# A change to a kernel

A Trainium2 kernel in raw Bass. Each change is traced through the code before it is run; then its result is given, and at the end why.

## The inputs

From the reference program:

~~~python
kernel_name = 'mk_adj_preln_d1_adj_r2_5d5061'
_drawn_inputs = setup_inputs
def setup_inputs(seed: int=0):
    np.random.seed(seed)
    _w = jnp.asarray
    def _rec_inputs():
        import jax
        import jax.numpy as jnp
        _gk = jax.random.key(seed)
        x = -0.0005207 + 1.001 * jax.random.normal(jax.random.fold_in(_gk, 1), (8, 1024, 128), jnp.float32)
        _a = jax.random.bernoulli(jax.random.fold_in(_gk, 2), 0.00195312, (8, 1024, 1024))
        _a = jnp.logical_or(_a, jnp.swapaxes(_a, -1, -2))
        _a = jnp.logical_or(_a, jnp.eye(1024, dtype=bool))
        adj = _a.astype(jnp.int32)
        return (x, adj)
    x, adj = _rec_inputs()
    def _L0_gnn_setup():
        import jax, jax.numpy as jnp
        import numpy as np
        B, N, IN_F, OUT_F, H, NUM_EDGE_TYPES = (16, 256, 128, 128, 8, 50)
        HEAD_DIM = OUT_F // H
        LN_EPS = 1e-05
        key = jax.random.key(seed)
        ks = jax.random.split(key, 8)
        x = jax.random.normal(ks[0], (B, N, IN_F), dtype=jnp.float32)
        adj = jax.random.randint(ks[1], (B, N, N), 0, 2, dtype=jnp.int32)
        edge_types = jax.random.randint(ks[2], (B, N, N), 0, NUM_EDGE_TYPES, dtype=jnp.int32)
        W = jax.random.normal(ks[3], (IN_F, OUT_F), dtype=jnp.float32) / np.sqrt(IN_F)
        a1 = jax.random.normal(ks[4], (HEAD_DIM,), dtype=jnp.float32) / np.sqrt(HEAD_DIM)
        a2 = jax.random.normal(ks[5], (HEAD_DIM,), dtype=jnp.float32) / np.sqrt(HEAD_DIM)
        edge_emb = jax.random.normal(ks[6], (NUM_EDGE_TYPES, H), dtype=jnp.float32) * 0.02
        edge_emb = edge_emb.at[0].set(0.0)
        ln_gamma = jnp.ones((OUT_F,), dtype=jnp.float32)
        ln_beta = jnp.zeros((OUT_F,), dtype=jnp.float32)
        return {'x': x, 'adj': adj, 'edge_types': edge_types, 'W': W, 'a1': a1, 'a2': a2, 'edge_emb': edge_emb, 'ln_gamma': ln_gamma, 'ln_beta': ln_beta}
    _L0_gnn_all = _L0_gnn_setup()
    _L0_gnn_in = {k: v for k, v in _L0_gnn_all.items() if k in ('W', 'a1', 'a2', 'edge_emb', 'ln_gamma', 'ln_beta')}
    del _L0_gnn_all
    return {'x': x, 'adj': adj, 'L0_gnn_W': _L0_gnn_in['W'], 'L0_gnn_a1': _L0_gnn_in['a1'], 'L0_gnn_a2': _L0_gnn_in['a2'], 'L0_gnn_edge_emb': _L0_gnn_in['edge_emb'], 'L0_gnn_ln_gamma': _L0_gnn_in['ln_gamma'], 'L0_gnn_ln_beta': _L0_gnn_in['ln_beta']}
def setup_inputs(seed=0):
    import zlib
    import numpy as np
    out = dict(_drawn_inputs(seed))
    spreads = {'L0_gnn_ln_gamma': (1.0, 0.2), 'L0_gnn_ln_beta': (0.0, 0.1)}
    factors = {'L0_gnn_edge_emb': 32.15}
    for name, (base, spread) in spreads.items():
        noise = np.random.default_rng([zlib.crc32(name.encode()), seed]).standard_normal(out[name].shape)
        drawn = base * np.exp(spread * noise) if base else spread * noise
        out[name] = jnp.asarray(drawn.astype(out[name].dtype))
    for name, factor in factors.items():
        out[name] = (out[name] * factor).astype(out[name].dtype)
    return out
~~~

## The kernel

This version passes the check below.

~~~python
import numpy as np
import concourse.bass as bass
from concourse import mybir
from contextlib import ExitStack
F32 = mybir.dt.float32
BF16 = mybir.dt.bfloat16
FP8 = mybir.dt.float8e4
U32 = mybir.dt.uint32
U8 = mybir.dt.uint8
ALU = mybir.AluOpType
ACT = mybir.ActivationFunctionType
AX = mybir.AxisListType
def gat_block(nc, x, adj, W, a1, a2, edge_emb, gamma, beta, out):
    Bn, N, F = x.shape
    H = edge_emb.shape[1]
    DH = F // H
    P = 128
    T = N // P
    R = 4
    K = T // R
    V = DH + 1
    C = 2 * V
    PARTS = 3
    CP = PARTS * C
    PITCH = 128
    BANK = 512
    NG = 4
    SLOPE = 0.2
    EPS = 1e-5
    BIG = float(2 ** 60)
    RHO_CAP = 100.0
    FIRST = [3, 1, 2, 2, 2, 2, 1, 1]
    MID = [1, 1, 1, 1, 0, 1, 0, 1]
    LAST = [1, 1, 2, 2, 2, 2, 2, 2]
    assert LAST[:2] == MID[:2]
    def dve_tiles(b):
        return (FIRST if b == 0 else LAST if b == Bn - 1 else MID) if isinstance(b, int) else MID
    def act_tiles(b):
        return [T - u for u in dve_tiles(b)]
    def count(tiles, b, h):
        if isinstance(b, int) and b == 0:
            return sum(tiles(0)[:h + 1])
        return sum(tiles(0)) + (b - 1) * sum(tiles(1)) + sum(tiles(b)[:h + 1])
    s1_rows = nc.dram_tensor("s1_rows", (2, H, N), F32, kind="Internal").ap()
    ctx = ExitStack()
    with ctx:
        def sb(name, shape, dt):
            return ctx.enter_context(nc.sbuf_tensor(name, shape, dt))
        def pb(name, shape, dt):
            return ctx.enter_context(nc.psum_tensor(name, shape, dt))
        def sem(name):
            return ctx.enter_context(nc.semaphore(name))
        ident = sb("ident", [P, P], F32)
        ones = sb("ones", [H, P], F32)
        minus_half = sb("minus_half", [P, T], F32)
        w_sb = sb("w_sb", [P, F], F32)
        a12 = sb("a12", [P, 2, DH], F32)
        wa_prod = sb("wa_prod", [P, 2, F], F32)
        w_s = sb("w_s", [P, 2 * H], F32)
        edge = sb("edge", [P, H], F32)
        gam = sb("gam", [P, F], F32)
        bet = sb("bet", [P, F], F32)
        x_ln = sb("x_ln", [P, T, F], F32)
        x_res = sb("x_res", [P, T, F], F32)
        stats = sb("stats", [P, T, 6], F32)
        mv = sb("mv", [P, T, 2], F32)
        var = sb("var", [P, T], F32)
        rs = sb("rs", [P, T], F32)
        xn = sb("xn", [P, T, F], F32)
        hT = sb("hT", [P, N], F32)
        hsum = sb("hsum", [P, 1], F32)
        hsum_rep = sb("hsum_rep", [P, P], F32)
        sn = sb("sn", [P, T, 2 * H], F32)
        thr = [sb(f"thr{p}", [P, T, H], F32) for p in range(2)]
        bigs2 = [sb(f"bigs2{p}", [P, T, H], F32) for p in range(2)]
        wsum = [sb(f"wsum{p}", [P, H, V], F32) for p in range(2)]
        sT = sb("sT", [H, N], F32)
        tmax = sb("tmax", [P, H], F32)
        smax = sb("smax", [H, 1], F32)
        smax_diag = sb("smax_diag", [H, H], F32)
        m_bc = sb("m_bc", [P, H], F32)
        expo = sb("expo", [P, 3, T, H], F32)
        bd = sb("bd", [P, 2, T, H], F32)
        rho = [sb(f"rho{p}", [P, T, H], F32) for p in range(2)]
        s1bc = sb("s1bc", [P, H, N], F32)
        xp = [sb(f"xp{p}", [P, T, H, PARTS, C], F32) for p in range(2)]
        adj8 = sb("adj8", [P, T, N], U8)
        mask = [sb(f"mask{p}", [P, K, N], U32) for p in range(2)]
        g = sb("g", [P, NG, K, N], U32)
        sumg = [sb(f"sumg{p}", [P, T, H, C], F32) for p in range(2)]
        summ = [sb(f"summ{p}", [P, T, H * V], F32) for p in range(2)]
        lone = sb("lone", [P, T], F32)
        num = sb("num", [P, T * H, V], F32)
        rden = sb("rden", [P, T * H], F32)
        agg = sb("agg", [P, T, F], F32)
        stats2 = sb("stats2", [P, T, 6], F32)
        mv2 = sb("mv2", [P, T, 2], F32)
        var2 = sb("var2", [P, T], F32)
        rs2 = sb("rs2", [P, T], F32)
        e_out = sb("e_out", [P, T, F], F32)
        acc = [pb(f"acc{q}", [P, T, PITCH], F32) for q in range(2)]
        mps = pb("mps", [P, 2, BANK], F32)
        fps = pb("fps", [P, 2 * BANK], F32)
        mps_flat = mps[:, :, :].rearrange("p a c -> p (a c)")
        g8 = g[:, :, :, :].bitcast(FP8).rearrange("p n k (i r) -> p n k i r", r=R)
        mask8 = [m[:, :, :].bitcast(FP8).rearrange("p k (i r) -> p k i r", r=R) for m in mask]
        xp16 = [q[:, :, :, :, :].bitcast(BF16).rearrange("p t h a (c w) -> p t h a c w", w=2)[:, :, :, :, :, 1]
                for q in xp]
        adj_w = adj8[:, :, :].bitcast(F32)
        const_ld = sem("const_ld")
        x_ln_ld = sem("x_ln_ld")
        x_res_ld = sem("x_res_ld")
        adj_ld = sem("adj_ld")
        s1_st = sem("s1_st")
        s1bc_ld = [sem(f"s1bc_ld{q}") for q in range(H // 2)]
        out_st = sem("out_st")
        ident_zero = sem("ident_zero")
        consts = sem("consts")
        waits_met = sem("waits_met")
        ws_prod = sem("ws_prod")
        ws_done = sem("ws_done")
        ln_stats = sem("ln_stats")
        ln_mv = sem("ln_mv")
        ln_var = sem("ln_var")
        ln_rs = sem("ln_rs")
        ln_done = sem("ln_done")
        hT_ps = sem("hT_ps")
        hT_done = sem("hT_done")
        hrep_done = sem("hrep_done")
        s_ps = sem("s_ps")
        sT_ps = sem("sT_ps")
        s1_kept = sem("s1_kept")
        s2_kept = sem("s2_kept")
        thr_done = sem("thr_done")
        wsum_done = sem("wsum_done")
        tmax_done = sem("tmax_done")
        tmax_ps = sem("tmax_ps")
        sT_done = sem("sT_done")
        smax_done = sem("smax_done")
        diag_done = sem("diag_done")
        m_ps = sem("m_ps")
        m_done = sem("m_done")
        expo_step = sem("expo_step")
        exp_done = sem("exp_done")
        wh_ps = sem("wh_ps")
        values_done = sem("values_done")
        rest1 = sem("rest1")
        xp_done = sem("xp_done")
        mask_ps = sem("mask_ps")
        mask_done = sem("mask_done")
        gen_act = sem("gen_act")
        gen_dve = sem("gen_dve")
        g_done = sem("g_done")
        acc_done = sem("acc_done")
        sumg_done = sem("sumg_done")
        mterm_ps = sem("mterm_ps")
        summ_done = sem("summ_done")
        p_sub = sem("p_sub")
        p_lone = sem("p_lone")
        p_rho = sem("p_rho")
        p_add = sem("p_add")
        p_fix = sem("p_fix")
        p_rden = sem("p_rden")
        p_agg = sem("p_agg")
        p_stats = sem("p_stats")
        p_mv = sem("p_mv")
        p_var = sem("p_var")
        p_rs = sem("p_rs")
        p_gam = sem("p_gam")
        p_z = sem("p_z")
        p_exp = sem("p_exp")
        p_y = sem("p_y")
        p_out = sem("p_out")
        def nodes(ap2d):
            return ap2d.rearrange("(k p r) f -> p k r f", k=K, p=P)
        def tiles(t):
            return t.rearrange("p (k r) f -> p k r f", k=K)
        def graph(ap, b):
            return ap[b, :, :] if isinstance(b, int) else ap[bass.ds(b, 1), :, :].rearrange("a n f -> (a n) f")
        block = ctx.enter_context(nc.Block())
        def settle(eng):
            eng.sem_inc(waits_met, 1)
        def is_zero(n):
            return isinstance(n, int) and n == 0
        def each_batch(eng, batch):
            batch(0, 0, True, False)
            with eng.Fori(0, Bn // 2 - 1) as i:
                batch(i * 2 + 1, 1, True, True)
                batch(i * 2 + 2, 0, True, True)
            batch(Bn - 1, 1, False, True)
        @block.sync
        def _(sp):
            sp.dma_start(x_ln[:, :, :].rearrange("p (k r) f -> p k r f", k=K), nodes(x[0, :, :])).then_inc(x_ln_ld, 16)
            sp.dma_start(w_sb[:, :], W).then_inc(const_ld, 16)
            for c, v in enumerate((a1, a2)):
                sp.dma_start(a12[:, c, :], v.rearrange("(a d) -> a d", a=1).broadcast_to([P, DH])).then_inc(const_ld, 16)
            sp.dma_start(edge[:, :], edge_emb[1:2, :].broadcast_to([P, H])).then_inc(const_ld, 16)
            for t_, v in ((gam, gamma), (bet, beta)):
                sp.dma_start(t_[:, :], v.rearrange("(a d) -> a d", a=1).broadcast_to([P, F])).then_inc(const_ld, 16)
            def scores_out(n, p):
                sp.wait_ge(sT_done, n + 1)
                sp.dma_start(s1_rows[p, :, :], sT[:, :]).then_inc(s1_st, 16)
                sp.wait_ge(s1_st, (n + 1) * 16)
                for q in range(H // 2):
                    if not is_zero(n):
                        sp.wait_ge(gen_act, count(act_tiles, n - 1, 2 * q + 1))
                        settle(sp)
                        sp.wait_ge(gen_dve, count(dve_tiles, n - 1, 2 * q + 1))
                        settle(sp)
                    sp.dma_start(s1bc[:, 2 * q:2 * q + 2, :],
                                 s1_rows[p:p + 1, 2 * q:2 * q + 2, :].broadcast_to([P, 2, N])).then_inc(s1bc_ld[q], 16)
            def load_x_ln(n):
                sp.wait_ge(ln_done, n)
                sp.dma_start(tiles(x_ln[:, :, :]), nodes(graph(x, n))).then_inc(x_ln_ld, 16)
            def store_out(n):
                sp.wait_ge(p_out, n + 1)
                sp.dma_start(nodes(graph(out, n)), tiles(x_res[:, :, :])).then_inc(out_st, 16)
            def load_x_res(n):
                if not is_zero(n):
                    sp.wait_ge(out_st, n * 16)
                sp.dma_start(tiles(x_res[:, :, :]), nodes(graph(x, n))).then_inc(x_res_ld, 16)
            scores_out(0, 0)
            def batch(b, p, front, post):
                if front:
                    load_x_ln(b + 1)
                    scores_out(b + 1, 1 - p)
                if post:
                    store_out(b - 1)
                load_x_res(b)
            each_batch(sp, batch)
            store_out(Bn - 1)
            sp.wait_ge(out_st, Bn * 16)
        @block.gpsimd
        def _(pool):
            pool.memset(ident[:, :], 0.0).then_inc(ident_zero, 1)
            pool.memset(ones[:, :], 1.0).then_inc(consts, 1)
            pool.memset(minus_half[:, :], -0.5).then_inc(consts, 1)
            pool.wait_ge(ident_zero, 1)
            pool.affine_select(out=ident[:, :], in_=ident[:, :], compare_op=ALU.not_equal, fill=1.0, base=0,
                               pattern=[[-1, P]], channel_multiplier=1).then_inc(consts, 1)
            for w in wsum:
                pool.memset(w[:, :, DH:V], float(N)).then_inc(consts, 1)
            def load_adj(n):
                pool.dma_start(tiles(adj8[:, :, :]), nodes(graph(adj, n))).then_inc(adj_ld, 16)
            def inverse_roots(n, var_done, var_, rs_, done):
                pool.wait_ge(var_done, n + 1)
                pool.tensor_tensor(rs_[:, :], var_[:, :], minus_half[:, :], ALU.pow).then_inc(done, 1)
            load_adj(0)
            pool.wait_ge(consts, 5)
            inverse_roots(0, ln_var, var, rs, ln_rs)
            def batch(b, p, front, post):
                if front:
                    pool.wait_ge(mask_ps, (b + 1) * K)
                    if is_zero(b):
                        pool.wait_ge(s1bc_ld[0], 16)
                    load_adj(b + 1)
                if front:
                    inverse_roots(b + 1, ln_var, var, rs, ln_rs)
                if post:
                    inverse_roots(b - 1, p_var, var2, rs2, p_rs)
            each_batch(pool, batch)
            inverse_roots(Bn - 1, p_var, var2, rs2, p_rs)
        @block.tensor
        def _(pe):
            pe.wait_ge(consts, 5)
            def mask_transpose(n, k):
                if k:
                    pe.wait_ge(mask_done, n * K + k)
                else:
                    pe.wait_ge(adj_ld, (n + 1) * 16)
                    if not is_zero(n):
                        pe.wait_ge(summ_done, n * (T // 2))
                for t in range(T):
                    last = nc.tensor.transpose(mps_flat[:, t * P:(t + 1) * P], adj_w[:, t, k * P:(k + 1) * P], ident[:, :])
                last.then_inc(mask_ps, 1)
            def h_transpose(n):
                pe.wait_ge(ln_done, n + 1)
                if not is_zero(n):
                    pe.wait_ge(values_done, n * 4)
                for t in range(T):
                    last = nc.tensor.transpose(fps[:, t * P:(t + 1) * P], xn[:, t, :], ident[:, :])
                last.then_inc(hT_ps, 1)
            def scores_by_row(n):
                pe.wait_ge(hT_done, n + 1)
                if is_zero(n):
                    pe.wait_ge(ws_done, 2)
                for c in range(N // BANK):
                    last = nc.tensor.matmul(fps[0:H, c * BANK:(c + 1) * BANK], w_s[:, 0:H], hT[:, c * BANK:(c + 1) * BANK],
                                            start=True, stop=True)
                last.then_inc(sT_ps, 1)
            def scores(n):
                pe.wait_ge(sT_done, n + 1)
                for t in range(T):
                    nc.tensor.matmul(fps[:, t * 2 * H:(t + 1) * 2 * H], hT[:, t * P:(t + 1) * P], w_s[:, :],
                                     start=True, stop=True)
                pe.wait_ge(hrep_done, n + 1)
                nc.tensor.matmul(fps[:, P:2 * P], hsum_rep[:, :], w_sb[:, :], start=True, stop=True).then_inc(s_ps, 1)
            def maxima_by_row(n):
                pe.wait_ge(tmax_done, n + 1)
                pe.wait_ge(wsum_done, n + 1)
                nc.tensor.transpose(fps[0:H, 0:P], tmax[:, :], ident[:, :]).then_inc(tmax_ps, 1)
            def largest(n):
                pe.wait_ge(diag_done, n + 1)
                nc.tensor.matmul(fps[:, 0:H], ones[:, :], smax_diag[:, :], start=True, stop=True).then_inc(m_ps, 1)
            def node_values(n):
                pe.wait_ge(m_done, n + 1)
                for t in range(T):
                    last = nc.tensor.matmul(fps[:, t * F:(t + 1) * F], hT[:, t * P:(t + 1) * P], w_sb[:, :],
                                            start=True, stop=True)
                last.then_inc(wh_ps, 1)
            def head(b, p, h):
                n = b * H + h
                pe.wait_ge(g_done, n + 1)
                if h >= 2 or not is_zero(b):
                    pe.wait_ge(sumg_done, n - 1)
                settle(pe)
                for t in range(T):
                    for j in range(T):
                        last = nc.tensor.matmul(acc[h % 2][:, t, 0:CP].rearrange("p (a c) -> p a c", a=PARTS),
                                                g8[:, h % NG, j // R, t * P:(t + 1) * P, j % R],
                                                xp16[p][:, j, h, :, :],
                                                start=(j == 0), stop=(j == T - 1))
                last.then_inc(acc_done, 1)
            def mterm(b, p, q):
                if q:
                    pe.wait_ge(summ_done, b * (T // 2) + q)
                else:
                    pe.wait_ge(mask_done, (b + 1) * K)
                settle(pe)
                for c in range(2):
                    t = 2 * q + c
                    for j in range(T):
                        last = nc.tensor.matmul(mps[:, c, 0:PARTS * H * V],
                                                mask8[p][:, j // R, t * P:(t + 1) * P, j % R],
                                                xp16[p][:, j, :, :, V:C].rearrange("p h a c -> p a h c"),
                                                start=(j == 0), stop=(j == T - 1))
                last.then_inc(mterm_ps, 1)
            mask_transpose(0, 0)
            h_transpose(0)
            scores_by_row(0)
            mask_transpose(0, 1)
            scores(0)
            maxima_by_row(0)
            largest(0)
            node_values(0)
            def batch(b, p, front, post):
                pe.wait_ge(xp_done, b + 1)
                for h in range(H):
                    head(b, p, h)
                    if front:
                        if h == 0:
                            h_transpose(b + 1)
                        elif h == 1:
                            scores_by_row(b + 1)
                        elif h == 2:
                            scores(b + 1)
                        elif h == 3:
                            maxima_by_row(b + 1)
                        elif h == 4:
                            largest(b + 1)
                            mask_transpose(b + 1, 0)
                        elif h == 5:
                            node_values(b + 1)
                        elif h == 6:
                            mask_transpose(b + 1, 1)
                    if h < T // 2:
                        mterm(b, p, h)
            each_batch(pe, batch)
        @block.scalar
        def _(act):
            def gen(b, p, h, between=None):
                n = b * H + h
                first = isinstance(b, int) and b == 0
                act.wait_ge(s1bc_ld[h // 2], (b + 1) * 16)
                if h == 0:
                    act.wait_ge(thr_done, (b + 1) * 2)
                if not (first and h < NG):
                    act.wait_ge(acc_done, n - NG + 1)
                settle(act)
                for j in range(dve_tiles(b)[h], T):
                    if between and j == T // 2:
                        between()
                        settle(act)
                    nc.scalar.activation(g8[:, h % NG, j // R, :, j % R], s1bc[:, h, :], ACT.Relu,
                                         bias=bigs2[p][:, j, h:h + 1], scale=BIG, saturate=False).then_inc(gen_act, 1)
            def h_out(n):
                act.wait_ge(hT_ps, n + 1)
                nc.scalar.activation(hT[:, :], fps[:, :], ACT.Relu, accum_out=hsum[:, :]).then_inc(hT_done, 1)
            def h_rep(n):
                act.wait_ge(hT_done, n + 1)
                nc.scalar.activation(hsum_rep[:, :], hsum[:, :].broadcast_to([P, P]), ACT.Copy).then_inc(hrep_done, 1)
            def rows_out(n):
                act.wait_ge(sT_ps, n + 1)
                if not is_zero(n):
                    act.wait_ge(s1_st, n * 16)
                nc.scalar.activation(sT[:, :], fps[0:H, :], ACT.Copy).then_inc(sT_done, 1)
            def exps(n, p):
                act.wait_ge(expo_step, (n + 1) * 4)
                nc.scalar.activation(bd[:, :, :, :], expo[:, 0:2, :, :], ACT.Exp).then_inc(exp_done, 1)
                nc.scalar.activation(rho[p][:, :, :], expo[:, 2, :, :], ACT.Exp).then_inc(exp_done, 1)
            def out_exp(n):
                act.wait_ge(p_z, (n + 1) * T)
                nc.scalar.activation(e_out[:, :, :], agg[:, :, :], ACT.Exp, bias=1.0).then_inc(p_exp, 1)
            h_out(0)
            h_rep(0)
            rows_out(0)
            exps(0, 0)
            gen(0, 0, 0)
            gen(0, 0, 1)
            def batch(b, p, front, post):
                for h in range(H):
                    step = None
                    if front and h == 1:
                        step = lambda: (h_out(b + 1), h_rep(b + 1))
                    if front and h == 2:
                        step = lambda: rows_out(b + 1)
                    if post and h == (4 if front else 5):
                        step = lambda: out_exp(b - 1)
                    if front and h == 5:
                        exps(b + 1, 1 - p)
                    if h < H - 2:
                        gen(b, p, h + 2, step)
                    elif front:
                        gen(b + 1, 1 - p, h + 2 - H, step)
            each_batch(act, batch)
            out_exp(Bn - 1)
        @block.vector
        def _(dve):
            v = nc.vector
            def gen(b, p, h):
                n = b * H + h
                first = isinstance(b, int) and b == 0
                dve.wait_ge(s1bc_ld[h // 2], (b + 1) * 16)
                if not (first and h < NG):
                    dve.wait_ge(acc_done, n - NG + 1)
                settle(dve)
                for j in range(dve_tiles(b)[h]):
                    v.tensor_scalar(g8[:, h % NG, j // R, :, j % R], s1bc[:, h, :], thr[p][:, j, h:h + 1], None,
                                    ALU.is_gt, saturate=False).then_inc(gen_dve, 1)
            def mask_g(b, p, h):
                dve.wait_ge(gen_act, count(act_tiles, b, h))
                dve.wait_ge(gen_dve, count(dve_tiles, b, h))
                if h == 0:
                    dve.wait_ge(mask_done, (b + 1) * K)
                v.tensor_tensor(g[:, h % NG, :, :], g[:, h % NG, :, :], mask[p][:, :, :], ALU.bitwise_and).then_inc(g_done, 1)
            def sum_parts(b, p, h):
                dve.wait_ge(acc_done, b * H + h + 1)
                v.tensor_reduce(sumg[p][:, :, h, :], acc[h % 2][:, :, 0:CP].rearrange("p t (a c) -> p t c a", a=PARTS),
                                axis=AX.X, op=ALU.add).then_inc(sumg_done, 1)
            def sum_mterm(b, p, q):
                dve.wait_ge(mterm_ps, b * (T // 2) + q + 1)
                v.tensor_reduce(summ[p][:, 2 * q:2 * q + 2, :],
                                mps[:, :, 0:PARTS * H * V].rearrange("p t (a c) -> p t c a", a=PARTS),
                                axis=AX.X, op=ALU.add).then_inc(summ_done, 1)
            def mask_out(n, p, k):
                dve.wait_ge(mask_ps, n * K + k + 1)
                v.tensor_scalar(mask[p][:, k, :], mps_flat.bitcast(U32), 3, None,
                                ALU.logical_shift_left).then_inc(mask_done, 1)
            def ln_in(n):
                dve.wait_ge(x_ln_ld, (n + 1) * 16)
                for t in range(T):
                    v.bn_stats(stats[:, t, :], x_ln[:, t, :]).then_inc(ln_stats, 1)
                dve.wait_ge(ln_stats, (n + 1) * T)
                settle(dve)
                for t in range(T):
                    v.bn_aggr(mv[:, t, :], stats[:, t, :]).then_inc(ln_mv, 1)
                dve.wait_ge(ln_mv, (n + 1) * T)
                v.tensor_scalar(var[:, :], mv[:, :, 1], EPS, None, ALU.add).then_inc(ln_var, 1)
            def ln_out(n):
                dve.wait_ge(ln_rs, n + 1)
                if not is_zero(n):
                    dve.wait_ge(hT_ps, n)
                for t in range(T):
                    last = v.tensor_scalar(xn[:, t, :], x_ln[:, t, :], mv[:, t, 0:1], rs[:, t:t + 1],
                                           ALU.subtract, ALU.mult)
                last.then_inc(ln_done, 1)
            def keep_scores(n, p):
                dve.wait_ge(s_ps, n + 1)
                if not (isinstance(n, int) and n < 2):
                    dve.wait_ge(p_fix, (n - 1) * T)
                s = fps[:, 0:2 * H * T].rearrange("p (t c) -> p t c", t=T)
                v.tensor_tensor(sn[:, :, H:2 * H], s[:, :, H:2 * H],
                                edge[:, :].rearrange("p (a h) -> p a h", a=1).broadcast_to([P, T, H]), ALU.add).then_inc(s2_kept, 1)
                v.tensor_copy(sn[:, :, 0:H], s[:, :, 0:H]).then_inc(s1_kept, 1)
                dve.wait_ge(s2_kept, n + 1)
                v.reduce_max(tmax[:, :], sn[:, :, H:2 * H].rearrange("p t h -> p h t"), axis=AX.X).then_inc(tmax_done, 1)
                v.tensor_copy(wsum[p][:, :, 0:DH], fps[:, P:2 * P].rearrange("p (h c) -> p h c", h=H)).then_inc(wsum_done, 1)
                v.tensor_scalar(thr[p][:, :, :], sn[:, :, H:2 * H], -1.0, None, ALU.mult).then_inc(thr_done, 1)
                v.tensor_scalar(bigs2[p][:, :, :], sn[:, :, H:2 * H], BIG, None, ALU.mult).then_inc(thr_done, 1)
            def row_max(n):
                dve.wait_ge(tmax_ps, n + 1)
                v.reduce_max(smax[:, :], fps[0:H, 0:P], axis=AX.X).then_inc(smax_done, 1)
                dve.wait_ge(smax_done, n + 1)
                v.tensor_scalar(smax_diag[:, :], ident[0:H, 0:H], smax[:, 0:1], None, ALU.mult).then_inc(diag_done, 1)
            def exponents(n):
                dve.wait_ge(m_ps, n + 1)
                v.tensor_copy(m_bc[:, :], fps[:, 0:H]).then_inc(m_done, 1)
                dve.wait_ge(m_done, n + 1)
                m = m_bc[:, :].rearrange("p (a h) -> p a h", a=1).broadcast_to([P, T, H])
                if not is_zero(n):
                    dve.wait_ge(exp_done, n * 2)
                dve.wait_ge(s1_kept, n + 1)
                v.tensor_tensor(expo[:, 0, :, :], sn[:, :, H:2 * H], m, ALU.subtract).then_inc(expo_step, 1)
                v.tensor_tensor(expo[:, 2, :, :], sn[:, :, 0:H], m, ALU.add).then_inc(expo_step, 1)
                dve.wait_ge(expo_step, n * 4 + 2)
                v.tensor_scalar(expo[:, 1, :, :], expo[:, 0, :, :], SLOPE, None, ALU.mult).then_inc(expo_step, 1)
                v.tensor_scalar(expo[:, 2, :, :], expo[:, 2, :, :], RHO_CAP, 1.0 - SLOPE, ALU.min, ALU.mult).then_inc(expo_step, 1)
            def values(n, p):
                dve.wait_ge(wh_ps, n + 1)
                dve.wait_ge(exp_done, n * 2 + 2)
                wh = fps[:, :].rearrange("p (q c) -> p q c", c=DH)
                q = xp[p][:, :, :, 0, :].rearrange("p t h c -> p (t h) c")
                for c in range(2):
                    f = bd[:, c, :, :].rearrange("p t (h a) -> p (t h) a", a=1)
                    v.tensor_tensor(q[:, :, c * V:c * V + DH], wh, f.broadcast_to([P, T * H, DH]), ALU.mult).then_inc(values_done, 1)
                    v.tensor_copy(q[:, :, c * V + DH:(c + 1) * V], f).then_inc(values_done, 1)
            def split(n, p):
                w = [xp[p][:, :, :, a, :].rearrange("p t h c -> p (t h) c") for a in range(PARTS)]
                up = [xp16[p][:, :, :, a, :].rearrange("p t h c -> p (t h) c") for a in range(PARTS)]
                dve.wait_ge(values_done, (n + 1) * 4)
                v.tensor_tensor(w[1], w[0], up[0], ALU.subtract).then_inc(rest1, 1)
                dve.wait_ge(rest1, n + 1)
                v.tensor_tensor(w[2], w[1], up[1], ALU.subtract).then_inc(xp_done, 1)
            def combine(n, p):
                dve.wait_ge(sumg_done, (n + 1) * H)
                dve.wait_ge(summ_done, (n + 1) * (T // 2))
                sg = sumg[p][:, :, :, :].rearrange("p t h c -> p (t h) c")
                sm = summ[p][:, :, :].rearrange("p t (h c) -> p (t h) c", c=V)
                r = rho[p][:, :, :].rearrange("p t (h a) -> p (t h) a", a=1).broadcast_to([P, T * H, V])
                v.tensor_scalar(lone[:, :], summ[p][:, :, DH], 0.0, None, ALU.is_equal).then_inc(p_lone, 1)
                v.tensor_tensor(num[:, :, :], sg[:, :, 0:V], r, ALU.mult).then_inc(p_rho, 1)
                dve.wait_ge(p_lone, n + 1)
                v.tensor_tensor(sm, sm, sg[:, :, V:C], ALU.subtract).then_inc(p_sub, 1)
                dve.wait_ge(p_rho, n + 1)
                dve.wait_ge(p_sub, n + 1)
                v.tensor_tensor(num[:, :, :], num[:, :, :], sm, ALU.add).then_inc(p_add, 1)
            def mend(n, p):
                dve.wait_ge(p_add, n + 1)
                dve.wait_ge(wsum_done, n + 1)
                nt = num[:, :, :].rearrange("p (t h) c -> p t (h c)", t=T)
                for t in range(T):
                    v.scalar_tensor_tensor(nt[:, t, :], wsum[p][:, :, :].rearrange("p h c -> p (h c)"), lone[:, t:t + 1],
                                           nt[:, t, :], ALU.mult, ALU.add).then_inc(p_fix, 1)
            def normalise(n):
                dve.wait_ge(p_fix, (n + 1) * T)
                v.reciprocal(rden[:, :], num[:, :, DH]).then_inc(p_rden, 1)
                dve.wait_ge(p_rden, n + 1)
                v.tensor_tensor(agg[:, :, :].rearrange("p t (h c) -> p (t h) c", c=DH), num[:, :, 0:DH],
                                rden[:, :].rearrange("p (q a) -> p q a", a=1).broadcast_to([P, T * H, DH]),
                                ALU.mult).then_inc(p_agg, 1)
            def out_stats(n):
                dve.wait_ge(p_agg, n + 1)
                for t in range(T):
                    v.bn_stats(stats2[:, t, :], agg[:, t, :]).then_inc(p_stats, 1)
                dve.wait_ge(p_stats, (n + 1) * T)
                settle(dve)
                for t in range(T):
                    v.bn_aggr(mv2[:, t, :], stats2[:, t, :]).then_inc(p_mv, 1)
                dve.wait_ge(p_mv, (n + 1) * T)
                v.tensor_scalar(var2[:, :], mv2[:, :, 1], EPS, None, ALU.add).then_inc(p_var, 1)
            def out_norm(n):
                for t in range(T):
                    v.scalar_tensor_tensor(agg[:, t, :], agg[:, t, :], mv2[:, t, 0:1], gam[:, :], ALU.subtract,
                                           ALU.mult).then_inc(p_gam, 1)
            def out_beta(n):
                dve.wait_ge(p_rs, n + 1)
                dve.wait_ge(p_gam, (n + 1) * T)
                for t in range(T):
                    v.scalar_tensor_tensor(agg[:, t, :], agg[:, t, :], rs2[:, t:t + 1], bet[:, :], ALU.mult,
                                           ALU.add).then_inc(p_z, 1)
            def out_elu(n):
                dve.wait_ge(p_z, (n + 1) * T)
                dve.wait_ge(x_res_ld, (n + 1) * 16)
                v.scalar_tensor_tensor(x_res[:, :, :], agg[:, :, :], -1.0, x_res[:, :, :], ALU.max, ALU.add).then_inc(p_y, 1)
                dve.wait_ge(p_y, n + 1)
                dve.wait_ge(p_exp, n + 1)
                v.scalar_tensor_tensor(x_res[:, :, :], e_out[:, :, :], 1.0, x_res[:, :, :], ALU.min, ALU.add).then_inc(p_out, 1)
            ln_in(0)
            ln_out(0)
            dve.wait_ge(const_ld, 6 * 16)
            for c in range(2):
                v.tensor_tensor(wa_prod[:, c, :].rearrange("p (h d) -> p h d", h=H),
                                w_sb[:, :].rearrange("p (h d) -> p h d", h=H),
                                a12[:, c:c + 1, :].broadcast_to([P, H, DH]), ALU.mult).then_inc(ws_prod, 1)
            dve.wait_ge(ws_prod, 2)
            v.tensor_reduce(w_s[:, :], wa_prod[:, :, :].rearrange("p c (h d) -> p (c h) d", h=H), axis=AX.X,
                            op=ALU.add).then_inc(ws_done, 1)
            v.tensor_scalar(bet[:, :], bet[:, :], -1.0, None, ALU.add).then_inc(ws_done, 1)
            mask_out(0, 0, 0)
            mask_out(0, 0, 1)
            keep_scores(0, 0)
            row_max(0)
            exponents(0)
            values(0, 0)
            split(0, 0)
            gen(0, 0, 0)
            def batch(b, p, front, post):
                for h in range(H):
                    if h < H - 1:
                        gen(b, p, h + 1)
                    mask_g(b, p, h)
                    if front:
                        if h == 0:
                            ln_in(b + 1)
                        if h == 3:
                            keep_scores(b + 1, 1 - p)
                        if h == 5:
                            exponents(b + 1)
                    if h:
                        sum_parts(b, p, h - 1)
                    if 0 < h <= T // 2:
                        sum_mterm(b, p, h - 1)
                    if front:
                        if h == 4:
                            row_max(b + 1)
                        if h == 5:
                            mask_out(b + 1, 1 - p, 0)
                        if h == 6:
                            values(b + 1, 1 - p)
                        if h == 7:
                            mask_out(b + 1, 1 - p, 1)
                            split(b + 1, 1 - p)
                            gen(b + 1, 1 - p, 0)
                    if post:
                        if h == 0:
                            combine(b - 1, 1 - p)
                    if front and h == 0:
                        ln_out(b + 1)
                    if post:
                        if h == 0:
                            mend(b - 1, 1 - p)
                        if h == 1:
                            normalise(b - 1)
                        if h == 2:
                            out_stats(b - 1)
                            out_norm(b - 1)
                        if h == 3:
                            out_beta(b - 1)
                        if h == 6:
                            out_elu(b - 1)
                sum_parts(b, p, H - 1)
            each_batch(dve, batch)
            combine(Bn - 1, 1)
            mend(Bn - 1, 1)
            normalise(Bn - 1)
            out_stats(Bn - 1)
            out_norm(Bn - 1)
            out_beta(Bn - 1)
            out_elu(Bn - 1)
_INS = ['x', 'adj', 'L0_gnn_W', 'L0_gnn_a1', 'L0_gnn_a2', 'L0_gnn_edge_emb', 'L0_gnn_ln_gamma', 'L0_gnn_ln_beta']
def kernel(**inputs):
    import concourse.bacc as _bacc
    from concourse.bass_utils import run_bass_kernel_spmd as _run
    nc = _bacc.Bacc("TRN2", target_bir_lowering=False, num_devices=1)
    arrays, args = {}, []
    for name in _INS:
        a = np.ascontiguousarray(inputs[name])
        arrays[f"in_{name}_dram"] = a
        args.append(nc.dram_tensor(f"in_{name}_dram", a.shape, mybir.dt.from_np(a.dtype), kind="ExternalInput").ap())
    o = nc.dram_tensor("out_0_dram", inputs['x'].shape, F32, kind="ExternalOutput").ap()
    gat_block(nc, *args, o)
    r = _run(nc, [arrays], core_ids=[0])
    return r.results[0]["out_0_dram"]
~~~

## The check

Each version is built for the chip and then run in the instruction-level simulator with its race detector on. The run must end, and the outputs must be finite and agree with the reference within bounds. A version can fail by a data race, a semaphore race, a deadlock, NaN or inf, wrong values, a read of memory that it has not written, or a refusal by the build. The simulator fills memory that was never written with NaN and refuses most reads of bytes that still belong to an earlier tile. The race detector takes semaphore waits and drains, with what follows from them, as order. Queue order serves between TensorE's matmuls and transposes, except in the row-tile case below; on another engine it does not order a compute instruction's write after an earlier compute instruction's read, whatever the distance. It also counts as data races, when nothing orders them, two engines on one PSUM bank and 32-partition quadrant, reads included; two matmuls from different row tiles of one tiling mode into one bank and quadrant; and two Pool instructions in which different Q7 cores both read or both write the same 16 partitions, the cores being counted from each operand's start partition. A wait on an engine's compute instruction covers its earlier compute instructions. Most reads of SBUF or PSUM bytes last written under another tensor's name are refused, padding included.

## Change 1, to the kernel above

~~~diff
--- before.py
+++ after.py
@@ -32,6 +32,8 @@
     FIRST = [3, 1, 2, 2, 2, 2, 1, 1]
     MID = [1, 1, 1, 1, 0, 1, 0, 1]
     LAST = [1, 1, 2, 2, 2, 2, 2, 2]
+    SUM_CUTS = [0, 4, 6, 7]
+    MEAN_CUTS = [0, 6, 7]
     assert LAST[:2] == MID[:2]
     def dve_tiles(b):
         return (FIRST if b == 0 else LAST if b == Bn - 1 else MID) if isinstance(b, int) else MID
@@ -119,6 +121,7 @@
         waits_met = sem("waits_met")
         ws_prod = sem("ws_prod")
         ws_done = sem("ws_done")
+        bet_done = sem("bet_done")
         ln_stats = sem("ln_stats")
         ln_mv = sem("ln_mv")
         ln_var = sem("ln_var")
@@ -283,7 +286,7 @@
             def scores_by_row(n):
                 pe.wait_ge(hT_done, n + 1)
                 if is_zero(n):
-                    pe.wait_ge(ws_done, 2)
+                    pe.wait_ge(ws_done, 1)
                 for c in range(N // BANK):
                     last = nc.tensor.matmul(fps[0:H, c * BANK:(c + 1) * BANK], w_s[:, 0:H], hT[:, c * BANK:(c + 1) * BANK],
                                             start=True, stop=True)
@@ -295,16 +298,15 @@
                                      start=True, stop=True)
                 pe.wait_ge(hrep_done, n + 1)
                 nc.tensor.matmul(fps[:, P:2 * P], hsum_rep[:, :], w_sb[:, :], start=True, stop=True).then_inc(s_ps, 1)
-            def maxima_by_row(n):
+            def maxima_by_row(n, ps):
                 pe.wait_ge(tmax_done, n + 1)
                 pe.wait_ge(wsum_done, n + 1)
-                nc.tensor.transpose(fps[0:H, 0:P], tmax[:, :], ident[:, :]).then_inc(tmax_ps, 1)
-            def largest(n):
+                nc.tensor.transpose(ps[0:H, 0:P], tmax[:, :], ident[:, :]).then_inc(tmax_ps, 1)
+            def largest(n, ps):
                 pe.wait_ge(diag_done, n + 1)
-                nc.tensor.matmul(fps[:, 0:H], ones[:, :], smax_diag[:, :], start=True, stop=True).then_inc(m_ps, 1)
-            def node_values(n):
-                pe.wait_ge(m_done, n + 1)
-                for t in range(T):
+                nc.tensor.matmul(ps[:, 0:H], ones[:, :], smax_diag[:, :], start=True, stop=True).then_inc(m_ps, 1)
+            def node_values(n, t0, t1):
+                for t in range(t0, t1):
                     last = nc.tensor.matmul(fps[:, t * F:(t + 1) * F], hT[:, t * P:(t + 1) * P], w_sb[:, :],
                                             start=True, stop=True)
                 last.then_inc(wh_ps, 1)
@@ -340,9 +342,11 @@
             scores_by_row(0)
             mask_transpose(0, 1)
             scores(0)
-            maxima_by_row(0)
-            largest(0)
-            node_values(0)
+            pe.wait_ge(mask_done, K)
+            maxima_by_row(0, mps_flat)
+            node_values(0, 0, T // 2)
+            largest(0, mps_flat)
+            node_values(0, T // 2, T)
             def batch(b, p, front, post):
                 pe.wait_ge(xp_done, b + 1)
                 for h in range(H):
@@ -355,12 +359,13 @@
                         elif h == 2:
                             scores(b + 1)
                         elif h == 3:
-                            maxima_by_row(b + 1)
+                            maxima_by_row(b + 1, fps)
                         elif h == 4:
-                            largest(b + 1)
+                            largest(b + 1, fps)
                             mask_transpose(b + 1, 0)
                         elif h == 5:
-                            node_values(b + 1)
+                            pe.wait_ge(m_done, b + 2)
+                            node_values(b + 1, 0, T)
                         elif h == 6:
                             mask_transpose(b + 1, 1)
                     if h < T // 2:
@@ -487,14 +492,14 @@
                 v.tensor_copy(wsum[p][:, :, 0:DH], fps[:, P:2 * P].rearrange("p (h c) -> p h c", h=H)).then_inc(wsum_done, 1)
                 v.tensor_scalar(thr[p][:, :, :], sn[:, :, H:2 * H], -1.0, None, ALU.mult).then_inc(thr_done, 1)
                 v.tensor_scalar(bigs2[p][:, :, :], sn[:, :, H:2 * H], BIG, None, ALU.mult).then_inc(thr_done, 1)
-            def row_max(n):
+            def row_max(n, ps=fps):
                 dve.wait_ge(tmax_ps, n + 1)
-                v.reduce_max(smax[:, :], fps[0:H, 0:P], axis=AX.X).then_inc(smax_done, 1)
+                v.reduce_max(smax[:, :], ps[0:H, 0:P], axis=AX.X).then_inc(smax_done, 1)
                 dve.wait_ge(smax_done, n + 1)
                 v.tensor_scalar(smax_diag[:, :], ident[0:H, 0:H], smax[:, 0:1], None, ALU.mult).then_inc(diag_done, 1)
-            def exponents(n):
+            def exponents(n, ps=fps):
                 dve.wait_ge(m_ps, n + 1)
-                v.tensor_copy(m_bc[:, :], fps[:, 0:H]).then_inc(m_done, 1)
+                v.tensor_copy(m_bc[:, :], ps[:, 0:H]).then_inc(m_done, 1)
                 dve.wait_ge(m_done, n + 1)
                 m = m_bc[:, :].rearrange("p (a h) -> p a h", a=1).broadcast_to([P, T, H])
                 if not is_zero(n):
@@ -506,7 +511,7 @@
                 v.tensor_scalar(expo[:, 1, :, :], expo[:, 0, :, :], SLOPE, None, ALU.mult).then_inc(expo_step, 1)
                 v.tensor_scalar(expo[:, 2, :, :], expo[:, 2, :, :], RHO_CAP, 1.0 - SLOPE, ALU.min, ALU.mult).then_inc(expo_step, 1)
             def values(n, p):
-                dve.wait_ge(wh_ps, n + 1)
+                dve.wait_ge(wh_ps, n + 2)
                 dve.wait_ge(exp_done, n * 2 + 2)
                 wh = fps[:, :].rearrange("p (q c) -> p q c", c=DH)
                 q = xp[p][:, :, :, 0, :].rearrange("p t h c -> p (t h) c")
@@ -521,35 +526,46 @@
                 v.tensor_tensor(w[1], w[0], up[0], ALU.subtract).then_inc(rest1, 1)
                 dve.wait_ge(rest1, n + 1)
                 v.tensor_tensor(w[2], w[1], up[1], ALU.subtract).then_inc(xp_done, 1)
-            def combine(n, p):
-                dve.wait_ge(sumg_done, (n + 1) * H)
+            def steps(n, h0, cuts=SUM_CUTS):
+                return n + 1 + cuts.index(h0)
+            def combine(n, p, h0=0, h1=H):
+                done = steps(n, h0)
+                heads = h1 - h0
+                dve.wait_ge(sumg_done, n * H + h1)
                 dve.wait_ge(summ_done, (n + 1) * (T // 2))
-                sg = sumg[p][:, :, :, :].rearrange("p t h c -> p (t h) c")
-                sm = summ[p][:, :, :].rearrange("p t (h c) -> p (t h) c", c=V)
-                r = rho[p][:, :, :].rearrange("p t (h a) -> p (t h) a", a=1).broadcast_to([P, T * H, V])
-                v.tensor_scalar(lone[:, :], summ[p][:, :, DH], 0.0, None, ALU.is_equal).then_inc(p_lone, 1)
-                v.tensor_tensor(num[:, :, :], sg[:, :, 0:V], r, ALU.mult).then_inc(p_rho, 1)
+                sg = sumg[p][:, :, h0:h1, :]
+                sm = summ[p][:, :, :].rearrange("p t (h c) -> p t h c", c=V)[:, :, h0:h1, :]
+                nm = num[:, :, :].rearrange("p (t h) c -> p t h c", t=T)[:, :, h0:h1, :]
+                r = rho[p][:, :, h0:h1].rearrange("p t (h a) -> p t h a", a=1).broadcast_to([P, T, heads, V])
+                if h0 == 0:
+                    v.tensor_scalar(lone[:, :], summ[p][:, :, DH], 0.0, None, ALU.is_equal).then_inc(p_lone, 1)
+                v.tensor_tensor(nm, sg[:, :, :, 0:V], r, ALU.mult).then_inc(p_rho, 1)
                 dve.wait_ge(p_lone, n + 1)
-                v.tensor_tensor(sm, sm, sg[:, :, V:C], ALU.subtract).then_inc(p_sub, 1)
-                dve.wait_ge(p_rho, n + 1)
-                dve.wait_ge(p_sub, n + 1)
-                v.tensor_tensor(num[:, :, :], num[:, :, :], sm, ALU.add).then_inc(p_add, 1)
-            def mend(n, p):
-                dve.wait_ge(p_add, n + 1)
+                v.tensor_tensor(sm, sm, sg[:, :, :, V:C], ALU.subtract).then_inc(p_sub, 1)
+                dve.wait_ge(p_rho, done)
+                dve.wait_ge(p_sub, done)
+                v.tensor_tensor(nm, nm, sm, ALU.add).then_inc(p_add, 1)
+            def mend(n, p, h0=0, h1=H):
+                dve.wait_ge(p_add, steps(n, h0))
                 dve.wait_ge(wsum_done, n + 1)
-                nt = num[:, :, :].rearrange("p (t h) c -> p t (h c)", t=T)
-                for t in range(T):
-                    v.scalar_tensor_tensor(nt[:, t, :], wsum[p][:, :, :].rearrange("p h c -> p (h c)"), lone[:, t:t + 1],
+                nt = num[:, :, :].rearrange("p (t h) c -> p t (h c)", t=T)[:, :, h0 * V:h1 * V]
+                for t in range(T):
+                    v.scalar_tensor_tensor(nt[:, t, :], wsum[p][:, h0:h1, :].rearrange("p h c -> p (h c)"), lone[:, t:t + 1],
                                            nt[:, t, :], ALU.mult, ALU.add).then_inc(p_fix, 1)
-            def normalise(n):
-                dve.wait_ge(p_fix, (n + 1) * T)
-                v.reciprocal(rden[:, :], num[:, :, DH]).then_inc(p_rden, 1)
-                dve.wait_ge(p_rden, n + 1)
-                v.tensor_tensor(agg[:, :, :].rearrange("p t (h c) -> p (t h) c", c=DH), num[:, :, 0:DH],
-                                rden[:, :].rearrange("p (q a) -> p q a", a=1).broadcast_to([P, T * H, DH]),
+            def normalise(n, h0=0, h1=H):
+                done = steps(n, h0, MEAN_CUTS)
+                heads = h1 - h0
+                mended = n + 1 + (0 if h1 == H and h0 == 0 else len([c for c in SUM_CUTS if 0 < c < h1]))
+                dve.wait_ge(p_fix, mended * T)
+                nm = num[:, :, :].rearrange("p (t h) c -> p t h c", t=T)[:, :, h0:h1, :]
+                rd = rden[:, :].rearrange("p (t h) -> p t h", t=T)[:, :, h0:h1]
+                v.reciprocal(rd, nm[:, :, :, DH]).then_inc(p_rden, 1)
+                dve.wait_ge(p_rden, done)
+                v.tensor_tensor(agg[:, :, h0 * DH:h1 * DH].rearrange("p t (h c) -> p t h c", c=DH), nm[:, :, :, 0:DH],
+                                rd.rearrange("p t (h a) -> p t h a", a=1).broadcast_to([P, T, heads, DH]),
                                 ALU.mult).then_inc(p_agg, 1)
-            def out_stats(n):
-                dve.wait_ge(p_agg, n + 1)
+            def out_stats(n, pieces=1):
+                dve.wait_ge(p_agg, n + pieces)
                 for t in range(T):
                     v.bn_stats(stats2[:, t, :], agg[:, t, :]).then_inc(p_stats, 1)
                 dve.wait_ge(p_stats, (n + 1) * T)
@@ -564,6 +580,7 @@
                                            ALU.mult).then_inc(p_gam, 1)
             def out_beta(n):
                 dve.wait_ge(p_rs, n + 1)
+                dve.wait_ge(bet_done, 1)
                 dve.wait_ge(p_gam, (n + 1) * T)
                 for t in range(T):
                     v.scalar_tensor_tensor(agg[:, t, :], agg[:, t, :], rs2[:, t:t + 1], bet[:, :], ALU.mult,
@@ -576,7 +593,6 @@
                 dve.wait_ge(p_exp, n + 1)
                 v.scalar_tensor_tensor(x_res[:, :, :], e_out[:, :, :], 1.0, x_res[:, :, :], ALU.min, ALU.add).then_inc(p_out, 1)
             ln_in(0)
-            ln_out(0)
             dve.wait_ge(const_ld, 6 * 16)
             for c in range(2):
                 v.tensor_tensor(wa_prod[:, c, :].rearrange("p (h d) -> p h d", h=H),
@@ -585,15 +601,24 @@
             dve.wait_ge(ws_prod, 2)
             v.tensor_reduce(w_s[:, :], wa_prod[:, :, :].rearrange("p c (h d) -> p (c h) d", h=H), axis=AX.X,
                             op=ALU.add).then_inc(ws_done, 1)
-            v.tensor_scalar(bet[:, :], bet[:, :], -1.0, None, ALU.add).then_inc(ws_done, 1)
+            ln_out(0)
+            v.tensor_scalar(bet[:, :], bet[:, :], -1.0, None, ALU.add).then_inc(bet_done, 1)
             mask_out(0, 0, 0)
             mask_out(0, 0, 1)
             keep_scores(0, 0)
-            row_max(0)
-            exponents(0)
+            row_max(0, mps_flat)
+            exponents(0, mps_flat)
+            gen(0, 0, 0)
             values(0, 0)
             split(0, 0)
-            gen(0, 0, 0)
+            def pieces(h1):
+                for cuts, sums in ((SUM_CUTS, True), (MEAN_CUTS, False)):
+                    for h0, end in zip(cuts, cuts[1:] + [H]):
+                        if end == h1 and sums:
+                            combine(Bn - 1, 1, h0, h1)
+                            mend(Bn - 1, 1, h0, h1)
+                        elif end == h1:
+                            normalise(Bn - 1, h0, h1)
             def batch(b, p, front, post):
                 for h in range(H):
                     if h < H - 1:
@@ -638,12 +663,12 @@
                             out_beta(b - 1)
                         if h == 6:
                             out_elu(b - 1)
+                    if not front:
+                        pieces(h)
                 sum_parts(b, p, H - 1)
             each_batch(dve, batch)
-            combine(Bn - 1, 1)
-            mend(Bn - 1, 1)
-            normalise(Bn - 1)
-            out_stats(Bn - 1)
+            pieces(H)
+            out_stats(Bn - 1, len(MEAN_CUTS))
             out_norm(Bn - 1)
             out_beta(Bn - 1)
             out_elu(Bn - 1)
~~~

### Trace

1. The hunks in order.
 - Adds SUM_CUTS [0,4,6,7] and MEAN_CUTS [0,6,7].
 - Adds semaphore bet_done.
 - `scores_by_row(0)` waits ws_done 1 instead of 2.
 - `maxima_by_row` and `largest` take a PSUM target; `node_values` takes a tile range and loses its m_done wait.
 - PE prologue: maxima and largest go to mps, and node_values is split in two.
 - PE batch: fps is passed, and an explicit m_done b+2 wait is added.
 - DVE: `row_max` and `exponents` take the PSUM source; `values` waits wh_ps n+2.
 - `combine`, `mend`, `normalise` work on head ranges, `combine` and `normalise` with 4-D views; `out_stats` waits n+pieces.
 - `out_beta` waits bet_done.
 - DVE prologue: ln_out(0) goes after w_s, the bet update increments bet_done, and gen(0,0,0) precedes values(0,0).
 - `pieces` runs in the last batch and at the tail.

2. ws_done. Its only reader is PE. The tensor_reduce writing w_s now makes the sole increment, so 1 means w_s is written. DVE's const_ld 96 wait precedes it, which also orders w_sb for PE. Nothing is lost.

3. bet. It is updated in place after the const_ld wait, and `out_beta` waits bet_done 1 before reading. One increment exists, so the wait has one meaning.

4. ln_out(0) moved. It needs ln_rs 1. Pool gives that after consts 5 and ln_var 1, and ln_in(0) is still first on DVE. const_ld comes from SP loads with no prior wait. No cycle. Does ln_in(1) overwrite mv while ln_out(0) still reads it? keep_scores(0) waits s2_kept 1, issued after ln_out(0), so those reads are covered.

5. PE prologue, bank by bank. acc0, acc1, mps and fps take 4 KiB each: 16 KiB, two banks each. `pe.wait_ge(mask_done, K)` = 2 covers mask_out(0,0,0) and (0,0,1), the DVE readers of mps. Then the transpose writes mps_flat[0:8,0:128].

6. Does node_values(0,0,4), writing fps columns 0..511, race with DVE reading scores there? keep_scores reads fps in s2_kept, s1_kept and finally the wsum copy; thr and bigs2 read sn. The wait `wsum_done, n + 1` in maxima_by_row precedes node_values and covers all three. ACT's read of fps[0:H,:] is closed by sT_done 1 in scores(0). After that row_max and exponents read mps, so no DVE access meets fps bank 0 until values.

7. `largest(0, mps_flat)` waits diag_done 1; that instruction follows the row_max read, which smax_done already covered. It has K=8, another tiling mode than the K=128 transpose, and the diag_done chain orders the two. Its neighbour node_values(0,4,8) writes fps bank 1, another bank, while DVE copies mps[:,0:8]. The next PE write to mps is mterm(0,0,0), after `xp_done` 1; split comes after m_done on DVE, so the m_bc read is complete.

8. Written before read: mps[0:8,0:128] and mps[:,0:8] are written by PE under name mps before tmax_ps and m_ps. Both reads stay in those ranges. start=True on largest overwrites. `ps=fps` is a handle and mps_flat an AP; both are sliced in two dimensions, as mps_flat already is elsewhere.

9. wh_ps. Prologue gives 2; values(0) waits 2. Batch 0 gives 3; values(1) waits 3. Node 7 gives 9 and waits 9. PE's m_done wait b+2 equals the former n+1 with n=b+1. h_transpose(1) waits values_done 4, after the fps reads.

10. gen(0,0,0) before values. It reads thr0, written in keep_scores on the same queue. Is that read ordered? exponents waits expo_step 2, incremented by instructions after thr, so thr has landed. s1bc_ld[0] 16 depends only on sT_done, which ACT gives before exps. exps needs expo_step 4, issued before gen. No cycle; gen_dve totals and order are unchanged. g slot 0 has no earlier user.

11. Default combine in batches 1..7 (n=0..6): steps(n,0)=n+1, sumg_done n*8+8, and p_rho, p_sub, p_add reach n+1. normalise: `h1 == H and h0 == 0` gives mended n+1, p_fix (n+1)*8. So the counts equal the former ones. Views are [P,8,8,17] over the same bytes.

12. Last batch, b=7, p=1, `if not front`. pieces matches only ends 4, 6, 7, 8.
 - h=4: sum_parts(3) gives sumg_done 60 = 7*8+4, and sum_mterm(3) gives summ_done 32. combine(0,4): p_lone 8, p_rho and p_sub 8, wait 8. mend: p_add 8, p_fix 64.
 - h=6: sumg_done 62. combine(4,6) waits 9; p_fix 72. normalise(0,6): mended = 8+1 = 9, wait 72; p_rden 8, wait 8; p_agg 8.
 - h=7: sumg_done 63. combine waits 10, p_fix 80; normalise waits 80, p_rden 9, p_agg 9.
 - tail: sumg_done 64, wait 11, p_fix 88, normalise mended 11, wait 88, p_rden 10, p_agg 10. out_stats waits 7+3=10.
 All match. keep_scores's p_fix wait reaches at most 48, all met before the pieces begin.

13. Reuse of single buffers by early pieces. num: normalise(6) at h=1 reads it, and out_stats(6) waits p_agg 7 at h=2, before h=4. lone: mend(6)'s reads are covered by p_fix 56 in normalise(6). rden: same p_agg 7. agg: does normalise(7,0,6) at h=6 overwrite values of graph 6? out_elu(6) stands before `pieces(h)`, and it waits p_y 7 (its own agg read) and p_exp 7 (ACT's). Both readers are finished.

14. summ[1] column DH is read for lone only with h0=0, before the in-place subtraction; p_lone 8 holds that write back. Other heads' subtractions touch disjoint bytes. sum_parts(4..7) write heads outside 0:4 of sumg. That the detector is byte-exact between compute writes in SBUF is shown by ACT and DVE filling interleaved bytes of one g slot concurrently in the passing kernel.

15. Shapes. heads=4: sg[...,0:17], nm, r all [128,8,4,17]; three free dims, r with step 0 last. The Trainium skill gives the tensor-tensor layout as three 3-D patterns; read as free dims with partitions counted separately, this fits. tensor_reduce already takes three. mend: nt slice of 68, 34, 17, 17 columns against wsum[h0:h1] merged to the same count. agg slice 96, 16, 16 columns splits to (h,16). All operands are fp32 in SBUF from partition 0.

16. Weighing. Counts close at each wait, no cycle appears and arithmetic per element is unchanged. The riskiest new access is node_values(0,0,4) into fps bank 0 without m_done; `pe.wait_ge(wsum_done, n + 1)` together with the move of maxima into mps closes it. The remaining doubt is the builder accepting the 4-D operands. The forecast is that the version passes.

Verdict before the run: it passes the check (chance of passing: 91 in 100).

### Result

The version passed the check.

## Why change 1 passed

A near version failed with a data race:

~~~text
RaceCondition: Single-core race (core 0)
WRITE(agg) without proper synchronization with prior op READ(agg) which is Activation instruction #491, but this WRITE is only synchronized with Activation instructions through #476.
Prior Instruction I-3481 : ACT Activation wait:S[p_z]>=56 out=[dt.float32@e_out_set:[[1024, 128], [1, 1024]]] in=[dt.float32@agg_set:[[1024, 128], [1, 1024]], 1, 1, 0] func=ActivationFunctionType.Exp  update:S[p_exp]++1
[cut]
~~~

From that version to this one (the hunks that bear on the fault; one other is left out):

~~~diff
--- before.py
+++ after.py
@@ -33,5 +33,6 @@
     MID = [1, 1, 1, 1, 0, 1, 0, 1]
     LAST = [1, 1, 2, 2, 2, 2, 2, 2]
-    LAST_PIECES = [0, 4, 6, 7]
+    SUM_CUTS = [0, 4, 6, 7]
+    MEAN_CUTS = [0, 6, 7]
     assert LAST[:2] == MID[:2]
     def dve_tiles(b):
@@ -553,7 +554,8 @@
                                            nt[:, t, :], ALU.mult, ALU.add).then_inc(p_fix, 1)
             def normalise(n, h0=0, h1=H):
-                done = steps(n, h0)
+                done = steps(n, h0, MEAN_CUTS)
                 heads = h1 - h0
-                dve.wait_ge(p_fix, done * T)
+                mended = n + 1 + (0 if h1 == H and h0 == 0 else len([c for c in SUM_CUTS if 0 < c < h1]))
+                dve.wait_ge(p_fix, mended * T)
                 nm = num[:, :, :].rearrange("p (t h) c -> p t h c", t=T)[:, :, h0:h1, :]
                 rd = rden[:, :].rearrange("p (t h) -> p t h", t=T)[:, :, h0:h1]
@@ -610,9 +612,12 @@
             values(0, 0)
             split(0, 0)
-            def piece(i):
-                h0, h1 = (LAST_PIECES + [H])[i:i + 2]
-                combine(Bn - 1, 1, h0, h1)
-                mend(Bn - 1, 1, h0, h1)
-                normalise(Bn - 1, h0, h1)
+            def pieces(h1):
+                for cuts, sums in ((SUM_CUTS, True), (MEAN_CUTS, False)):
+                    for h0, end in zip(cuts, cuts[1:] + [H]):
+                        if end == h1 and sums:
+                            combine(Bn - 1, 1, h0, h1)
+                            mend(Bn - 1, 1, h0, h1)
+                        elif end == h1:
+                            normalise(Bn - 1, h0, h1)
             def batch(b, p, front, post):
                 for h in range(H):
@@ -659,10 +664,10 @@
                         if h == 6:
                             out_elu(b - 1)
-                    if not front and h in LAST_PIECES[1:]:
-                        piece(LAST_PIECES.index(h) - 1)
+                    if not front:
+                        pieces(h)
                 sum_parts(b, p, H - 1)
             each_batch(dve, batch)
-            piece(len(LAST_PIECES) - 1)
-            out_stats(Bn - 1, len(LAST_PIECES))
+            pieces(H)
+            out_stats(Bn - 1, len(MEAN_CUTS))
             out_norm(Bn - 1)
             out_beta(Bn - 1)
~~~

The place most easily broken is `agg` in the last batch. ACT's `out_exp(6)` reads all of it, issued inside `gen` at ACT's h = 5, while early pieces let DVE write graph 7's means into the same single buffer. The near version ran `piece(0)` at h = 4, and that included `normalise(Bn - 1, h0, h1)`. At that point DVE had waited on no increment that follows the Exp.

The message names this pair: a WRITE(agg) against the Activation that waits `S[p_z]>=56`, which is (6 + 1) * 8. The write was synchronized only through Activation #476, and the Exp is #491. The message does not name the writer; from the code it is likely the multiply in `normalise` for heads 0 to 3.

This version splits the cuts. `SUM_CUTS` still lets `combine` and `mend` run at h = 4, but those write `num`, `lone` and `summ`, not `agg`. `MEAN_CUTS = [0, 6, 7]` puts the first `normalise` at h = 6, where `pieces(h)` follows `out_elu(b - 1)`. Its `dve.wait_ge(p_exp, n + 1)` asks for 7 and so covers ACT's read. The `mended` formula keeps the `p_fix` waits matched to the separate cuts: 72, 80, 88. The deciding rule, that a semaphore wait must order a write after another engine's earlier read, comes from the stated check and the message.

The trace in hindsight. The forecast was right. Step 13 decided it: it asked whether `normalise(7,0,6)` overwrites values of graph 6 and closed this with `out_elu(6)` and p_exp 7, the order the near version lacked. Step 12's counts recompute: p_fix 64, 72, 80, 88; p_agg 8, 9, 10.



Step 16 named the `fps` bank 0 write as riskiest; the near run shows the risk that materialised was `agg`. Step 15's reading of the 3-D layout was a guess about the operand rules; the pass settles that the build accepts these shapes. It also settles for the checker the moved `gen(0, 0, 0)` and the `mps` prologue, and nothing about the chip.

To carry over. When a tail stage is cut into pieces that start inside the last batch, list for each single buffer a piece writes the previous graph's readers on other engines, and find the wait on their completion that stands before that piece.
